# A change to a kernel

A Trainium2 kernel in raw Bass. Each change is traced through the code before it is run; then its result is given, and at the end why.

## The inputs

From the reference program:

~~~python
kernel_name = 'mk_lm_tower_d2_tok_ids2048_r4_e3a833'
~~~

The reference program's inputs, by name, type and shape:

~~~text
x: int32 [8, 512]
L0_tok_emb_table: float32 [50257, 128]
L0_tok_conv_w: float32 [128, 128, 3]
L0_tok_conv_b: float32 [128]
L0_tok_spos0: float32 [128, 128]
L0_tok_spos1: float32 [128, 128]
L0_attn_wq: float32 [512, 512]
L0_attn_wk: float32 [128, 512]
L0_attn_wv: float32 [128, 512]
L0_attn_wo: float32 [512, 512]
L0_ffn_ln_gamma: float32 [512]
L0_ffn_ln_beta: float32 [512]
L0_ffn_spline_bases: float32 [64, 8, 16]
L0_ffn_spline_slopes: float32 [64, 8, 16]
L0_ffn_output_scale: float32 [64]
L1_attn_W_qkv: float32 [1536, 512]
L1_attn_b_qkv: float32 [1536]
L1_attn_W_out: float32 [512, 512]
L1_attn_b_out: float32 [512]
L1_ffn_gate_w: float32 [512, 8]
L1_ffn_w1: float32 [8, 512, 256]
L1_ffn_b1: float32 [8, 256]
L1_ffn_w2: float32 [8, 256, 512]
L1_ffn_b2: float32 [8, 512]
L1_ffn_shared_w1: float32 [512, 512]
L1_ffn_shared_b1: float32 [512]
L1_ffn_shared_w2: float32 [512, 512]
L1_ffn_shared_b2: float32 [512]
~~~

## The kernel

This version passes the check below. Parts that the changes do not touch are left out, as marked.

~~~python
from contextlib import ExitStack
import numpy as np
import concourse.bass as bass
from concourse import mybir
F32 = mybir.dt.float32
F32R = mybir.dt.float32r
BF16 = mybir.dt.bfloat16
U32 = mybir.dt.uint32
ALU = mybir.AluOpType
ACT = mybir.ActivationFunctionType
AX = mybir.AxisListType
ds = bass.ds
P = 128
B = 8
T = 512
D = T
NT = T // P
E_CH = 128
TAPS = 3
EPS = 1e-5
NTILE, SLICE, GRID = 64, 8, 16
NCLUSTER = 8
BIG = 1e30
H0, G0, DH0 = 32, 4, 16
H1, DH1 = 16, 32
E, HID = 8, 256
LOOKUP = 2 * SLICE * GRID + 3
# ... lines 28 to 55 left out
def flat(ap):
    return ap.rearrange("p a n -> p (a n)")
class Attention:
    def __init__(self, nc, ctx, name, heads, dh, shared_keys, q_planes, k_planes):
# ... lines 60 to 64 left out
        def sem(n):
            return ctx.enter_context(nc.semaphore(f"{name}_{n}"))
        self.stored = sem("qk_stored")
# ... lines 68 to 86 left out
    def units(self, b, gp, x):
        return (b * self.pairs + gp) * 32 + x + 1
    def copies(self, b, gp, x):
        return (b * self.pairs + gp) * 16 + x // 4 * 2 + x % 2 + 1
    def groups(self, b, gp, x):
        return (b * self.pairs + gp) * 2 + x // 16 + 1
    def copied(self, x):
        return self.copied_v if x % 4 >= 2 else self.copied_a
def load_heads(sp, at, b, gp):
    for g2 in range(2):
        it = b * at.pairs + gp
        sp.wait_ge(at.qk_free, it * 2 + g2 + 1)
        for n, (qp, kp) in enumerate(((0, 0), (0, 1), (1, 0))):
            rows = slice(n * at.dh, (n + 1) * at.dh)
            heads = (gp * 2 + g2) * 4
            sp.dma_start(at.q[g2][rows].bitcast(F32), at.q_planes[ds(b * 2 + qp, 1), ds(heads, 4)]
                         .rearrange("a h d s -> d (a h) s")).then_inc(at.loaded[g2], 16)
            keys = gp * 2 + g2 if at.shared else heads
            sp.dma_start(at.k[g2][rows].bitcast(F32), at.k_planes[ds(b * 2 + kp, 1), ds(keys, at.nk)]
                         .rearrange("a h d s -> d (a h) s")).then_inc(at.loaded[g2], 16)
# ... lines 107 to 170 left out
def attend_act(act, at, ps, b, gp, first, steps):
    for s in steps:
        x = s
        if x < 32:
            g2, j, i = x // 16, x % 16 // 4, x % 4
            act.wait_ge(at.max, at.units(b, gp, x))
            if not first or x >= 4:
                act.wait_ge(at.probs_t, at.units(b, gp, x - 4))
            act.activation(at.p[i][:, 0:(i + 1) * P], ps[i][:, 0:(i + 1) * P], ACT.Exp,
                           bias=at.mx[:, x % 8:x % 8 + 1], scale=1.0,
                           accum_out=at.sums[:, g2, i, j:j + 1]).then_inc(at.probs, 1)
        x = s - 4
        if x < 32 and x % 4 < 2 and (not first or x >= 0):
            act.wait_ge(at.probs_t, at.units(b, gp, x))
            if not first or x >= 4:
                act.wait_ge(at.pv, at.units(b, gp, x - 4))
            act.copy(at.pt[x % 4][:, 0:(x % 4 + 1) * P],
                     ps[4 + x % 2][:, 0:(x % 4 + 1) * P]).then_inc(at.copied_a, 1)
def over_pairs(eng, at, steps):
    steps(0, True, range(32))
    if at.pairs > 2:
        with eng.Fori(1, at.pairs) as gp:
            steps(gp, False, range(32))
    else:
        steps(1, False, range(32))
    steps(at.pairs - 1, False, range(32, 40))
def carry_wait(eng, carried):
    eng.sem_inc(carried, 1)
class Norm:
    def __init__(self, ctx, nc, name, per):
        self.per = per
        self.carried = ctx.enter_context(nc.semaphore(f"{name}_carried"))
        self.var = ctx.enter_context(nc.semaphore(f"{name}_var"))
        self.rstd = ctx.enter_context(nc.semaphore(f"{name}_rstd"))
# ... lines 205 to 209 left out
def norm_dve(dve, link, nm, x, out, b, k):
    for t in range(NT):
        last = dve.bn_stats(nm.stats[:, t], x[:, t])
    link(last)
    carry_wait(dve, nm.carried)
    for t in range(NT):
        last = dve.bn_aggr(nm.mv[:, t], nm.stats[:, t])
    link(last)
    dve.tensor_scalar(nm.ve[:], nm.mv[:, :, 1], EPS, None, ALU.add).then_inc(nm.var, 1)
    dve.wait_ge(nm.rstd, b * nm.per + k + 1)
    for t in range(NT):
        last = dve.tensor_scalar(out[:, t], x[:, t], nm.mv[:, t, 0:1], nm.r[:, t:t + 1], ALU.subtract, ALU.mult)
    return last
def norm_pool(pool, nm, power, b, k):
    pool.wait_ge(nm.var, b * nm.per + k + 1)
    pool.tensor_tensor(nm.r[:], nm.ve[:], power[:, 0:NT], ALU.pow).then_inc(nm.rstd, 1)
def chain(eng, sem, base, done):
    def link(ins):
        done[0] += 1
        ins.then_inc(sem, 1)
        eng.wait_ge(sem, base + done[0])
    return link
def phase_one(nc, keep, a, scratch):
    with ExitStack() as ctx:
        def sb(name, shape, dt=F32):
            return ctx.enter_context(nc.sbuf_tensor("a_" + name, shape, dt))
        def sem(name):
            return ctx.enter_context(nc.semaphore("a_" + name))
        ps = [ctx.enter_context(nc.psum_tensor(f"a_ps{i}", [P, T], F32)) for i in range(8)]
        at = Attention(nc, ctx, "a_at", H0, DH0, True, scratch["q0"], scratch["k0"])
# ... lines 240 to 314 left out
        tok_ready = sem("tok_ready")
# ... lines 316 to 334 left out
        o_psum = sem("o_psum")
        xn_ready = sem("xn_ready")
        hn_ready = sem("hn_ready")
        hn_out = sem("hn_out")
# ... lines 339 to 341 left out
        h_used = sem("h_used")
        dve_chain = sem("dve_chain")
        DVE_STEPS = 24
        with nc.Block() as block:
            @block.sync
            def _(sp):
                sp.dma_start(ids[:], a["ids"]).then_inc(ids_in, 16)
                for n, (_, c, w) in enumerate(wparts):
                    sp.dma_start(raw[:, :, c:c + w], a[("wq", "wk", "wv", "wo")[n]]).then_inc(raw_in, 16)
                loads = [(square, a["c_square"]), (pe_t, a["c_pe"]), (convw, a["convw"]), (spos, a["spos"]),
                         (slopes, a["slopes_rows"]),
                         (small, a["c_small"].partition_broadcast(P)), (convb, a["convb"].partition_broadcast(P)),
                         (gamma, a["gamma"].partition_broadcast(P)), (beta, a["beta"].partition_broadcast(P))]
                for to, of in loads:
                    sp.dma_start(to[:], of).then_inc(consts, 16)
                assert len(loads) == 9
                with sp.Fori(0, B) as b:
                    for m in range(NT + 1):
                        sp.wait_ge(qlo_ready, b * 5 + m + 1)
                        for plane, half in enumerate((qh, ql)):
                            to = (scratch["q0"][ds(b * 2 + plane, 1), m * 8:(m + 1) * 8] if m < NT
                                  else scratch["k0"][ds(b * 2 + plane, 1)])
                            sp.dma_start(to.rearrange("a h d s -> (a h d) s"), half[:, m].bitcast(F32)).then_inc(at.stored, 16)
                    sp.wait_ge(at.stored, b * 160 + 160)
                    load_heads(sp, at, b, 0)
                    with sp.Fori(1, at.pairs) as gp:
                        load_heads(sp, at, b, gp)
                    sp.wait_ge(hn_ready, b + 1)
                    sp.dma_start(scratch["h1"][ds(b, 1)].rearrange("a p n -> (a p) n"),
                                 hn[:].rearrange("p t n -> p (t n)")).then_inc(hn_out, 16)
                sp.wait_ge(hn_out, B * 16)
            @block.gpsimd
            def _(pool):
                pool.memset(power[:], -0.5).then_inc(pool_set, 1)
                pool.wait_ge(pool_set, 1)
                pool.wait_ge(ids_in, 16)
                pool.wait_ge(consts, 9 * 16)
                with pool.Fori(0, B) as b:
                    pool.wait_ge(tok_ready, b * 2)
                    pool.tensor_copy(ids_now[:], ids[:, ds(b * NT, NT)]).then_inc(ids_set, 1)
                    pool.wait_ge(ids_set, b + 1)
                    carry_wait(pool, pool_carried)
                    for t in range(NT):
                        pool.indirect_dma_start(
                            out=emb[:, t], out_offset=None, in_=a["table"],
                            in_offset=bass.IndirectOffsetOnAxis(ap=ids_now[:, t:t + 1], axis=0)).then_inc(emb_in, 16)
                    for k in range(2):
                        norm_pool(pool, nm, power, b, k)
                    pool.wait_ge(xn_ready, b + 1)
                    pool.wait_ge(hn_out, b * 16)
                    pool.tensor_tensor(hn[:], h[:], x[:], ALU.add).then_inc(hn_ready, 1)
                    norm_pool(pool, nm, power, b, 2)
                    pool.wait_ge(xn2_ready, b + 1)
                    pool.tensor_tensor(xf[:], xf[:], gamma[:].unsqueeze(1).to_broadcast([P, NT, D]), ALU.mult).then_inc(xf_ready, 1)
                    pool.wait_ge(xf_ready, b * 2 + 1)
                    pool.tensor_tensor(xf[:], xf[:], beta[:].unsqueeze(1).to_broadcast([P, NT, D]), ALU.add).then_inc(xf_ready, 1)
            @block.scalar
            def _(act):
                act.wait_ge(raw_in, 64)
                for w, c, n in wparts:
                    act.activation(w[:], raw[:, :, c:c + n], ACT.Sign).then_inc(w_ready, 1)
                act.wait_ge(ssum_ready, 1)
                act.activation(ssign[:], ssum[:], ACT.Sign).then_inc(ssign_ready, 1)
                act.wait_ge(bf_ready, 5)
                with act.Fori(0, B) as b:
                    for z in range(2):
                        act.wait_ge(tmx_ready, b * 2 + z + 1)
                        if z == 0:
                            act.wait_ge(h_used, b)
                        for t in range(NT):
                            last = act.activation(texp[:, t], tok[z][:, t], ACT.Exp, bias=tmx[:, t:t + 1], scale=1.0,
                                                  accum_out=tsum[:, t:t + 1])
                        last.then_inc(texp_ready, 1)
                        act.wait_ge(tok_t, b * 2 + z + 1)
                        if z == 0:
                            act.copy(xpad[:, TAPS - 1:], ps[0][:]).then_inc(xpad_ready, 1)
                        act.copy(h[:, 2 * z], ps[0][:]).then_inc(h_built, 1)
                        act.wait_ge(ext_psum, b * 2 + z + 1)
                        act.copy(h[:, 2 * z + 1], ps[2][:]).then_inc(h_built, 1)
                    def upper(k):
                        for c in range(NT):
                            act.wait_ge(xt_psum, b * 8 + k * 4 + c + 1)
                            act.copy(xh[:, c], ps[c][:]).then_inc(hi_ready, 1)
                    upper(0)
                    act.wait_ge(at.stored, b * 160)
                    for m in range(NT + 1):
                        act.wait_ge(q_psum, b * 5 + m + 1)
                        act.activation(qh[:, m], ps[(4 + m) % 8][:], ACT.Copy,
                                       scale=wscale[:, 4:5] if m < NT else wscale[:, 1:2]).then_inc(qhi_ready, 1)
                    over_pairs(act, at, lambda gp, first, steps: attend_act(act, at, ps, b, gp, first, steps))
                    upper(1)
                    act.wait_ge(xf_ready, b * 2 + 2)
                    act.activation(sg[:], xf[:], ACT.Sign).then_inc(sg_ready, 1)
            @block.vector
            def _(dve):
                dve.memset(xpad[:, 0:TAPS - 1], 0.0).then_inc(bf_ready, 1)
                dve.memset(keep["best"][:], -BIG).then_inc(bf_ready, 1)
                dve.wait_ge(consts, 9 * 16)
                dve.tensor_copy(ident_b[:], ident).then_inc(bf_ready, 1)
# ... lines 441 to 459 left out
                with dve.Fori(0, B) as b:
                    steps = [0]
                    link = chain(dve, dve_chain, b * DVE_STEPS, steps)
                    for z in range(2):
                        if z == 0:
                            dve.wait_ge(emb_in, b * 64 + 64)
                            dve.scalar_tensor_tensor(tok[0][:], emb[:], float(np.sqrt(np.float32(E_CH))), pe_t[:],
                                                     ALU.mult, ALU.add).then_inc(tok_ready, 1)
                        else:
                            dve.wait_ge(conv_psum, b + 1)
                            dve.tensor_tensor(tok[1][:], ps[3][:].rearrange("p (t c) -> p t c", t=NT),
                                              convb[:].unsqueeze(1).to_broadcast([P, NT, P]), ALU.add).then_inc(tok_ready, 1)
                        dve.wait_ge(tok_ready, b * 2 + z + 1)
                        dve.tensor_reduce(tmx[:], tok[z][:], AX.X, ALU.max, negate=True).then_inc(tmx_ready, 1)
                        dve.wait_ge(texp_ready, b * 2 + z + 1)
                        link(dve.reciprocal(trs[:], tsum[:]))
# ... lines 476 to 530 left out
                        last = dve.tensor_reduce(cmax[:, k], cand[:, k].rearrange("p t n -> p n t"), AX.X, ALU.max)
                    link(last)
                    dve.tensor_tensor(keep["best"][:], keep["best"][:], cmax[:], ALU.max).then_inc(h_used, 1)
                    dve.wait_ge(h_used, b + 1)
                    assert steps[0] == DVE_STEPS
            @block.tensor
            def _(pe):
# ... lines 538 to 548 left out
                with pe.Fori(0, B) as b:
                    def turn(to, of, ready):
                        for t in range(NT):
                            last = pe.transpose(to[:, t * P:(t + 1) * P], of[:, t], ident)
                        last.then_inc(ready, 1)
                    pe.wait_ge(h_used, b)
                    for z in range(2):
                        pe.wait_ge(tok_ready, b * 2 + z + 1)
                        if z == 1:
                            pe.wait_ge(h_built, b * 4 + 2)
                        turn(ps[0], tok[z], tok_t)
# ... lines 560 to 570 left out
                    def turn_rows():
                        for c in range(NT):
                            for t in range(NT):
                                last = pe.transpose(ps[c][:, t * P:(t + 1) * P], x[:, t, c * P:(c + 1) * P], ident)
                            last.then_inc(xt_psum, 1)
                    def product(out, left, right, k):
                        for c in range(NT):
                            pe.wait_ge(lo_ready, b * 8 + k * 4 + c + 1)
                            for half, hf in enumerate((xh, xl)):
                                last = pe.matmul(out, left(hf, c), right(hf, c), start=(c + half == 0), stop=(c == NT - 1 and half == 1))
                        return last
# ... lines 582 to 599 left out
def phase_two(nc, keep, a, scratch):
    with ExitStack() as ctx:
        def sb(name, shape, dt=F32):
            return ctx.enter_context(nc.sbuf_tensor("b_" + name, shape, dt))
        def sem(name):
            return ctx.enter_context(nc.semaphore("b_" + name))
        ps = [ctx.enter_context(nc.psum_tensor(f"b_ps{i}", [P, T], F32)) for i in range(8)]
        at = Attention(nc, ctx, "b_at", H1, DH1, False, scratch["q1"], scratch["k1"])
# ... lines 608 to 610 left out
        NCELL = SLICE * GRID
        QK_SCALE = [float(DH1) ** -0.5, 1.0]
# ... lines 613 to 619 left out
        wqkv = sb("wqkv", [P, NT, 3 * D])
        wout = sb("wout", [P, NT, D])
# ... lines 622 to 661 left out
        spread = sem("spread")
        x_ready = sem("x_ready")
        xt_psum = sem("xt_psum")
        xt_even = sem("xt_even")
        xt_odd = sem("xt_odd")
# ... lines 667 to 673 left out
        o_psum = sem("o_psum")
        h2_ready = sem("h2_ready")
        h2_out = sem("h2_out")
        tile_stored = sem("tile_stored")
        dve_chain = sem("dve_chain")
        DVE_STEPS = 28
        with nc.Block() as block:
            @block.sync
            def _(sp):
                loads = [(square[:], a["c_square"]), (rope[:], a["c_rope"]), (wqkv[:], a["wqkv"]), (wout[:], a["wout"]),
                         (lookup[:, 0:2 * NCELL], a["splines"]), (lookup[:, 2 * NCELL + 2:], a["output_scale"]),
                         (small[:], a["c_small"].partition_broadcast(P)), (bqkv[:], a["bqkv"].partition_broadcast(P)),
                         (bout[:], a["bout"].partition_broadcast(P))]
                for to, of in loads:
                    sp.dma_start(to, of).then_inc(consts, 16)
                assert len(loads) == 9
                with sp.Fori(0, B) as b:
                    sp.wait_ge(h2_ready, b * 4)
                    sp.dma_start(h[:].rearrange("p t n -> p (t n)"),
                                 scratch["h1"][ds(b, 1)].rearrange("a p n -> (a p) n")).then_inc(h_in, 16)
                    for t in range(NT):
                        for s in range(2):
                            sp.wait_ge(qlo_ready, b * 8 + t * 2 + s + 1)
                            for plane, half in enumerate((half_h, half_l)):
                                to = scratch["q1" if s == 0 else "k1"][ds(b * 2 + plane, 1)]
                                sp.dma_start(to.rearrange("a (c h) d s -> (h d) (a c) s", c=4)[:, :, t * P:(t + 1) * P],
                                             half[s][:].bitcast(F32)).then_inc(at.stored, 16)
                        sp.wait_ge(at.stored, b * 256 + (t + 1) * 64)
                        sp.sem_inc(tile_stored, 1)
                    with sp.Fori(0, at.pairs) as gp:
                        load_heads(sp, at, b, gp)
                    sp.wait_ge(h2_ready, b * 4 + 4)
                    sp.dma_start(scratch["h2"][ds(b, 1)].rearrange("a p n -> (a p) n"),
                                 h2[:].rearrange("p t n -> p (t n)")).then_inc(h2_out, 16)
                sp.wait_ge(h2_out, B * 16)
            @block.gpsimd
            def _(pool):
                pool.memset(power[:], -0.5).then_inc(pool_set, 1)
                pool.wait_ge(pool_set, 1)
                pool.wait_ge(consts, 9 * 16)
                with pool.Fori(0, B) as b:
                    pool.wait_ge(delta_ready, b + 1)
                    pool.wait_ge(h2_out, b * 16)
                    for t in range(NT):
                        pool.tensor_tensor(h2[:, t].rearrange("p (n s) -> p n s", s=SLICE),
                                           oh[:, t].unsqueeze(2).to_broadcast([P, NTILE, SLICE]),
                                           delta[:, t].unsqueeze(1).to_broadcast([P, NTILE, SLICE]), ALU.mult).then_inc(spread, 1)
                    pool.wait_ge(h_in, b * 16 + 16)
                    pool.wait_ge(spread, b * 5 + 4)
                    pool.tensor_tensor(h2[:], h2[:], h[:], ALU.add).then_inc(spread, 1)
                    norm_pool(pool, nm, power, b, 0)
                    for t in range(NT):
                        pool.wait_ge(qkv_taken, b * 8 + t * 2 + 1)
                        src = qk[:].rearrange("p (n two d) -> p n two d", two=2, d=DH1 // 2)
                        dst = qk_sin[:].rearrange("p (n two d) -> p n two d", two=2, d=DH1 // 2)
                        for half in range(2):
                            pool.tensor_tensor(dst[:, :, half], src[:, :, 1 - half],
                                               rope[:, 1, t, half * 16:(half + 1) * 16].unsqueeze(1).to_broadcast([P, 2 * H1, 16]),
                                               ALU.mult).then_inc(rot_ready, 1)
                        pool.wait_ge(rope_ready, b * 4 + t + 1)
            @block.scalar
            def _(act):
                act.wait_ge(ready, 2)
                with act.Fori(0, B) as b:
                    act.wait_ge(oht_psum, b + 1)
                    act.copy(oht[:], ps[0][0:NTILE, :]).then_inc(oht_ready, 1)
                    for t in range(NT):
                        act.wait_ge(look_psum, b * 4 + t + 1)
                        act.copy(look[:, t], ps[1 + t][:, 0:LOOKUP]).then_inc(look_ready, 1)
                    def turned(k):
                        for c in (0, 2):
                            act.wait_ge(xt_psum, b * 8 + k * 4 + c + 1)
                            act.copy(xt[:, c], ps[c][:]).then_inc(xt_even, 1)
                    turned(0)
                    for t in range(NT):
                        for s in range(2):
                            act.wait_ge(qkt_psum, b * 8 + t * 2 + s + 1)
                            if s == 0:
                                act.wait_ge(tile_stored, b * 4 + t)
                            act.activation(half_h[s][:], ps[4 + s][:].rearrange("p (c n) -> p c n", c=4), ACT.Copy,
                                           scale=QK_SCALE[s]).then_inc(qhi_ready, 1)
                    over_pairs(act, at, lambda gp, first, steps: attend_act(act, at, ps, b, gp, first, steps))
                    turned(1)
            @block.vector
            def _(dve):
                dve.wait_ge(consts, 9 * 16)
                dve.tensor_copy(ident_b[:], ident).then_inc(ready, 1)
                dve.tensor_copy(mask_b[:], causal).then_inc(ready, 1)
                dve.wait_ge(best_t, 2)
# ... lines 763 to 765 left out
                with dve.Fori(0, B) as b:
                    steps = [0]
                    link = chain(dve, dve_chain, b * DVE_STEPS, steps)
                    dve.wait_ge(spread, b * 5)
                    dve.tensor_copy(xs[:], keep["slice"][:, ds(b * NT, NT)])
                    dve.tensor_copy(oh[:], keep["onehot"][:, ds(b * NT, NT)]).then_inc(oh_ready, 1)
                    dve.wait_ge(look_ready, b * 4 + 4)
# ... lines 773 to 798 left out
                    link(dve.tensor_tensor(u16[:], u16[:], bs[:, 0], ALU.add))
                    dve.tensor_tensor(delta[:], u16[:].rearrange("p (t s) -> p t s", t=NT),
                                      scale.unsqueeze(2).to_broadcast([P, NT, SLICE]), ALU.mult).then_inc(delta_ready, 1)
                    dve.wait_ge(spread, b * 5 + 5)
                    norm_dve(dve, link, nm, h2, x, b, 0).then_inc(x_ready, 1)
                    def turned(k):
                        for c in (1, 3):
                            dve.wait_ge(xt_psum, b * 8 + k * 4 + c + 1)
                            dve.tensor_copy(xt[:, c], ps[c][:]).then_inc(xt_odd, 1)
                    turned(0)
                    for t in range(NT):
# ... lines 810 to 825 left out
                    for t in range(NT):
                        dve.wait_ge(o_psum, b * 4 + t + 1)
                        link(dve.tensor_tensor(h2[:, t], ps[4 + t][:], h2[:, t], ALU.add))
                        dve.tensor_tensor(h2[:, t], h2[:, t], bout[:], ALU.add).then_inc(h2_ready, 1)
                    assert steps[0] == DVE_STEPS
            @block.tensor
            def _(pe):
                pe.wait_ge(consts, 9 * 16)
                for k in range(2):
                    pe.transpose(ps[k][0:NTILE, 0:P], keep["best"][:, k], ident).then_inc(best_t, 1)
                pe.wait_ge(lookup_ready, 2)
                pe.wait_ge(ready, 2)
                pe.sem_inc(at.qk_free, 2)
                with pe.Fori(0, B) as b:
                    pe.wait_ge(oh_ready, b + 1)
                    carry_wait(pe, pe_carried)
                    for t in range(NT):
                        last = pe.transpose(ps[0][0:NTILE, t * P:(t + 1) * P], oh[:, t], ident)
                    last.then_inc(oht_psum, 1)
                    pe.wait_ge(oht_ready, b + 1)
                    pe.wait_ge(h2_ready, b * 4)
                    for t in range(NT):
                        pe.matmul(ps[1 + t][:, 0:LOOKUP], oht[:, t * P:(t + 1) * P], lookup[:],
                                  start=True, stop=True).then_inc(look_psum, 1)
                    def turn_rows():
                        for c in range(NT):
                            for t in range(NT):
                                last = pe.transpose(ps[c][:, t * P:(t + 1) * P], x[:, t, c * P:(c + 1) * P], ident)
                            last.then_inc(xt_psum, 1)
                    def product(out, t, w, k):
                        for c in range(NT):
                            pe.wait_ge(xt_odd if c % 2 else xt_even, b * 4 + k * 2 + c // 2 + 1)
                            last = pe.matmul(out, xt[:, c, t * P:(t + 1) * P], w(c), start=(c == 0), stop=(c == NT - 1))
                        return last
                    pe.wait_ge(look_ready, b * 4 + 4)
                    pe.wait_ge(x_ready, b + 1)
                    turn_rows()
                    for t in range(NT):
                        if t == 0:
                            pe.wait_ge(xt_odd, b * 4 + 2)
                            pe.wait_ge(xt_even, b * 4 + 2)
                        else:
                            pe.wait_ge(qkv_taken, b * 8 + t * 2)
                        for s in range(3):
                            last = product(ps[1 + s][:], t, lambda c: wqkv[:, c, s * D:(s + 1) * D], 0)
                        last.then_inc(qkv_psum, 1)
                        pe.wait_ge(rope_ready, b * 4 + t + 1)
                        for s in range(2):
                            if t > 0:
                                pe.wait_ge(qlo_ready, b * 8 + t * 2 + s - 1)
                            for c in range(NT):
                                last = pe.transpose(ps[4 + s][:, c * P:(c + 1) * P], qk_cos[:, s * D + c * P:s * D + (c + 1) * P], ident)
                            last.then_inc(qkt_psum, 1)
                    pe.wait_ge(qlo_ready, b * 8 + 8)
                    over_pairs(pe, at, lambda gp, first, steps: attend_pe(pe, at, ps, v, ident, ident_b[:], mask_b[:], b, gp, first, steps))
                    pe.wait_ge(at.normed, b * at.pairs * 2 + at.pairs * 2)
                    turn_rows()
                    for t in range(NT):
                        product(ps[4 + t][:], t, lambda c: wout[:, c], 1).then_inc(o_psum, 1)
def phase_three(nc, a, scratch, out):
    with ExitStack() as ctx:
        def sb(name, shape, dt=F32):
            return ctx.enter_context(nc.sbuf_tensor("m_" + name, shape, dt))
        def sem(name):
            return ctx.enter_context(nc.semaphore("m_" + name))
        ps = [ctx.enter_context(nc.psum_tensor(f"m_ps{i}", [P, T], F32)) for i in range(8)]
# ... lines 892 to 930 left out
        xt_even = sem("xt_even")
        xt_odd = sem("xt_odd")
# ... lines 933 to 944 left out
        y_ready = sem("y_ready")
        y_out = sem("y_out")
        dve_chain = sem("dve_chain")
        DVE_STEPS = 12
        NH = 2 * E + NT
        NG = 2 * E
        with nc.Block() as block:
            @block.sync
            def _(sp):
                loads = [(ident[:], a["c_square"]), (pick[:], a["c_pick"]), (earlier[:].rearrange("p a b -> p (a b)"), a["c_earlier"].partition_broadcast(P)),
                         (gate_w[:], a["gate_w"]), (w1[:], a["w1"]), (w2[:], a["w2"]), (s1[:], a["s1"]), (s2[:], a["s2"]),
                         (b1[:], a["b1"]), (b2[0:E], a["b2"]), (b2[E:E + 1], a["sb2"])]
                for to, of in loads:
                    sp.dma_start(to, of).then_inc(consts, 16)
                assert len(loads) == 11
                with sp.Fori(0, B) as b:
                    sp.wait_ge(y_ready, b * 4)
                    sp.dma_start(h[0][:].rearrange("p t n -> p (t n)"),
                                 scratch["h2"][ds(b, 1)].rearrange("a p n -> (a p) n")).then_inc(h_in, 16)
                    sp.wait_ge(y_ready, b * 4 + 4)
                    sp.dma_start(out[ds(b, 1)].rearrange("a (t p) n -> p (a t) n", p=P), y[:]).then_inc(y_out, 16)
                sp.wait_ge(y_out, B * 16)
            @block.gpsimd
            def _(pool):
                pool.memset(power[:], -0.5).then_inc(pool_set, 1)
                pool.memset(euler[:], float(np.e)).then_inc(pool_set, 1)
                pool.wait_ge(pool_set, 2)
                with pool.Fori(0, B) as b:
                    norm_pool(pool, nm, power, b, 0)
                    pool.wait_ge(shifted_ready, b + 1)
                    pool.tensor_tensor(expo[:], euler[:], shifted[:], ALU.pow).then_inc(expo_ready, 1)
            @block.scalar
            def _(act):
                act.wait_ge(consts, 11 * 16)
                with act.Fori(0, B) as b:
                    for c in (0, 2):
                        act.wait_ge(xt_psum, b * 4 + c + 1)
                        act.copy(xt[:, c], ps[4 + c][:]).then_inc(xt_even, 1)
                    for n in range(NH):
                        act.wait_ge(hid_psum, b * NH + n + 1)
                        if n >= 3:
                            act.wait_ge(hid_used, b * NH + n - 2)
                        act.activation(act_out[n % 3][:], ps[4 + n % 2][:], ACT.Gelu, bias=b1[:, n:n + 1],
                                       scale=1.0).then_inc(hid_ready, 1)
            @block.vector
            def _(dve):
                dve.memset(gates_t[:], 1.0).then_inc(ones_set, 1)
                dve.wait_ge(ones_set, 1)
                dve.wait_ge(consts, 11 * 16)
                with dve.Fori(0, B) as b:
                    steps = [0]
                    link = chain(dve, dve_chain, b * DVE_STEPS, steps)
                    dve.wait_ge(h_in, b * 16 + 16)
                    norm_dve(dve, link, nm, h[0], x, b, 0).then_inc(x_ready, 1)
                    for c in (1, 3):
                        dve.wait_ge(xt_psum, b * 4 + c + 1)
                        dve.tensor_copy(xt[:, c], ps[4 + c][:]).then_inc(xt_odd, 1)
                    dve.wait_ge(logit_psum, b + 1)
                    link(dve.tensor_copy(logits[:], ps[4][:, 0:NT * E].rearrange("p (t e) -> p t e", t=NT)))
                    link(dve.tensor_reduce(best[:], logits[:], AX.X, ALU.max))
                    dve.tensor_tensor(shifted[:], logits[:], best[:].unsqueeze(2).to_broadcast([P, NT, E]),
                                      ALU.subtract).then_inc(shifted_ready, 1)
                    mine = logits[:].unsqueeze(3).to_broadcast([P, NT, E, E])
                    theirs = logits[:].unsqueeze(2).to_broadcast([P, NT, E, E])
                    dve.tensor_tensor(above[:].rearrange("p (t e) f -> p t e f", t=NT), theirs, mine, ALU.is_gt)
                    link(dve.tensor_tensor(equal[:].rearrange("p (t e) f -> p t e f", t=NT), theirs, mine, ALU.is_equal))
                    link(dve.tensor_tensor(equal[:].rearrange("p (t e) f -> p t (e f)", t=NT),
                                           equal[:].rearrange("p (t e) f -> p t (e f)", t=NT),
                                           earlier[:].rearrange("p e f -> p (e f)").unsqueeze(1).to_broadcast([P, NT, E * E]), ALU.mult))
                    link(dve.tensor_tensor(above[:], above[:], equal[:], ALU.add))
                    link(dve.tensor_reduce(rank[:], above[:], AX.X, ALU.add))
                    link(dve.tensor_scalar(chosen[:], rank[:], 2.0, None, ALU.is_lt))
                    dve.wait_ge(expo_ready, b + 1)
                    link(dve.tensor_tensor(gates[:].rearrange("p t e -> p (t e)"), expo[:].rearrange("p t e -> p (t e)"), chosen[:], ALU.mult))
                    link(dve.tensor_reduce(total[:], gates[:], AX.X, ALU.add))
                    link(dve.reciprocal(rtotal[:], total[:]))
                    dve.tensor_tensor(gates[:], gates[:], rtotal[:].unsqueeze(2).to_broadcast([P, NT, E]), ALU.mult).then_inc(gates_ready, 1)
                    dve.wait_ge(gates_psum, b + 1)
                    dve.tensor_copy(gates_t[0:E, :], ps[5][0:E, :]).then_inc(gates_t_ready, 1)
                    for n in range(NG):
                        dve.wait_ge(gate_psum, b * E + n // 2 + 1)
                        dve.wait_ge(hid_ready, b * NH + n + 1)
                        if n >= 3:
                            dve.wait_ge(hid_used, b * NH + n - 2)
                        dve.tensor_tensor(gated[n % 3][:], ps[6 + n // 2 % 2][:], act_out[n % 3][:], ALU.mult).then_inc(gated_ready, 1)
                    dve.wait_ge(y_out, b * 16)
                    dve.wait_ge(y_psum, b + 1)
                    for t in range(NT):
                        dve.tensor_tensor(y[:, t], ps[t][:], h[0][:, t], ALU.add).then_inc(y_ready, 1)
                    assert steps[0] == DVE_STEPS
            @block.tensor
            def _(pe):
                pe.wait_ge(ones_set, 1)
                pe.wait_ge(consts, 11 * 16)
                with pe.Fori(0, B) as b:
                    pe.wait_ge(x_ready, b + 1)
                    for c in range(NT):
                        for t in range(NT):
                            last = pe.transpose(ps[4 + c][:, t * P:(t + 1) * P], x[:, t, c * P:(c + 1) * P], ident[:, 0])
                        last.then_inc(xt_psum, 1)
                    pe.wait_ge(xt_even, b * 2 + 2)
                    pe.wait_ge(xt_odd, b * 2 + 2)
                    for t in range(NT):
                        for c in range(NT):
                            last = pe.matmul(ps[4][:, t * E:(t + 1) * E], xt[:, c, t * P:(t + 1) * P], gate_w[:, c],
                                             start=(c == 0), stop=(c == NT - 1))
                    last.then_inc(logit_psum, 1)
                    pe.wait_ge(gates_ready, b + 1)
                    carry_wait(pe, pe_carried)
                    for t in range(NT):
                        last = pe.transpose(ps[5][0:E, t * P:(t + 1) * P], gates[:, t], ident[:, 0])
                    last.then_inc(gates_psum, 1)
                    pe.wait_ge(gates_t_ready, b + 1)
                    pe.wait_ge(y_ready, b * 4)
                    def hidden(n):
                        if n % 2 == 0 and n < NG:
                            if n >= 4:
                                pe.wait_ge(gated_ready, b * NG + n - 2)
                            pe.matmul(ps[6 + n // 2 % 2][:], pick[:, n // 2 * P:(n // 2 + 1) * P], gates_t[0:E, :],
                                      start=True, stop=True).then_inc(gate_psum, 1)
                        if n >= 2:
                            pe.wait_ge(hid_ready, b * NH + n - 1)
                        for c in range(NT):
                            w = w1[:, c, n * P:(n + 1) * P] if n < NG else s1[:, c, (n - NG) * P:(n - NG + 1) * P]
                            last = pe.matmul(ps[4 + n % 2][:], w, xt[:, c], start=(c == 0), stop=(c == NT - 1))
                        last.then_inc(hid_psum, 1)
                    def output(n):
                        if n < NG:
                            pe.wait_ge(gated_ready, b * NG + n + 1)
                        else:
                            pe.wait_ge(hid_ready, b * NH + n + 1)
                        for t in range(NT):
                            left = (gated if n < NG else act_out)[n % 3][:, t * P:(t + 1) * P]
                            right = w2[:, n] if n < NG else s2[:, n - NG]
                            last = pe.matmul(ps[t][:], left, right, start=False, stop=(n == NH - 1))
                        last.then_inc(hid_used, 1)
                        return last
                    for t in range(NT):
                        pe.matmul(ps[t][:], gates_t[:, t * P:(t + 1) * P], b2[:], start=True, stop=False)
                    hidden(0)
                    for n in range(1, NH):
                        hidden(n)
                        output(n - 1)
                    output(NH - 1)
                    pe.matmul(ps[7][:, 0:P], ident[:, 0], ident[:, 0], start=True, stop=True).then_inc(y_psum, 1)
def program(nc, a, out):
    def dram(name, shape):
        return nc.dram_tensor(name, shape, F32).ap()
# ... lines 1093 to 1097 left out
    with ExitStack() as ctx:
        keep = {n: ctx.enter_context(nc.sbuf_tensor("keep_" + n, s, F32)) for n, s in (
# ... lines 1100 to 1107 left out
    def rows(w):
        return w.reshape(-1, P, w.shape[-1]).transpose(1, 0, 2)
# ... lines 1110 to 1134 left out
def kernel(**inputs):
# ... lines 1136 to 1140 left out
    a = {n[3:]: nc.dram_tensor(n, v.shape, mybir.dt.from_np(v.dtype), kind="ExternalInput").ap() for n, v in arrays.items()}
    out = nc.dram_tensor("out", (B, D, T), F32, kind="ExternalOutput").ap()
# ... lines 1143 to 1145 left out
~~~

## The check

Each version is built for the chip and then run in the instruction-level simulator with its race detector on. The run must end, and the outputs must be finite and agree with the reference within bounds. A version can fail by a data race, a semaphore race, a deadlock, NaN or inf, wrong values, a read of memory that it has not written, or a refusal by the build. The simulator fills memory that was never written with NaN and refuses most reads of bytes that still belong to an earlier tile. The race detector takes semaphore waits and drains, with what follows from them, as order. Queue order serves between TensorE's matmuls and transposes, except in the row-tile case below; on another engine it does not order a compute instruction's write after an earlier compute instruction's read, whatever the distance. It also counts as data races, when nothing orders them, two engines on one PSUM bank and 32-partition quadrant, reads included; two matmuls from different row tiles of one tiling mode into one bank and quadrant; and two Pool instructions in which different Q7 cores both read or both write the same 16 partitions, the cores being counted from each operand's start partition. A wait on an engine's compute instruction covers its earlier compute instructions. Most reads of SBUF or PSUM bytes last written under another tensor's name are refused, padding included.

## Change 1, to the kernel above

~~~diff
--- before.py
+++ after.py
@@ -345,6 +345,8 @@
         with nc.Block() as block:
             @block.sync
             def _(sp):
+                sp.sem_inc(at.stored, 1)
+                sp.sem_inc(hn_out, 1)
                 sp.dma_start(ids[:], a["ids"]).then_inc(ids_in, 16)
                 for n, (_, c, w) in enumerate(wparts):
                     sp.dma_start(raw[:, :, c:c + w], a[("wq", "wk", "wv", "wo")[n]]).then_inc(raw_in, 16)
@@ -362,14 +364,14 @@
                             to = (scratch["q0"][ds(b * 2 + plane, 1), m * 8:(m + 1) * 8] if m < NT
                                   else scratch["k0"][ds(b * 2 + plane, 1)])
                             sp.dma_start(to.rearrange("a h d s -> (a h d) s"), half[:, m].bitcast(F32)).then_inc(at.stored, 16)
-                    sp.wait_ge(at.stored, b * 160 + 160)
+                    sp.wait_ge(at.stored, b * 160 + 160 + 1)
                     load_heads(sp, at, b, 0)
                     with sp.Fori(1, at.pairs) as gp:
                         load_heads(sp, at, b, gp)
                     sp.wait_ge(hn_ready, b + 1)
                     sp.dma_start(scratch["h1"][ds(b, 1)].rearrange("a p n -> (a p) n"),
                                  hn[:].rearrange("p t n -> p (t n)")).then_inc(hn_out, 16)
-                sp.wait_ge(hn_out, B * 16)
+                sp.wait_ge(hn_out, B * 16 + 1)
             @block.gpsimd
             def _(pool):
                 pool.memset(power[:], -0.5).then_inc(pool_set, 1)
@@ -377,7 +379,7 @@
                 pool.wait_ge(ids_in, 16)
                 pool.wait_ge(consts, 9 * 16)
                 with pool.Fori(0, B) as b:
-                    pool.wait_ge(tok_ready, b * 2)
+                    pool.wait_ge(tok_ready, b * 2 + 1)
                     pool.tensor_copy(ids_now[:], ids[:, ds(b * NT, NT)]).then_inc(ids_set, 1)
                     pool.wait_ge(ids_set, b + 1)
                     carry_wait(pool, pool_carried)
@@ -388,7 +390,7 @@
                     for k in range(2):
                         norm_pool(pool, nm, power, b, k)
                     pool.wait_ge(xn_ready, b + 1)
-                    pool.wait_ge(hn_out, b * 16)
+                    pool.wait_ge(hn_out, b * 16 + 1)
                     pool.tensor_tensor(hn[:], h[:], x[:], ALU.add).then_inc(hn_ready, 1)
                     norm_pool(pool, nm, power, b, 2)
                     pool.wait_ge(xn2_ready, b + 1)
@@ -407,7 +409,7 @@
                     for z in range(2):
                         act.wait_ge(tmx_ready, b * 2 + z + 1)
                         if z == 0:
-                            act.wait_ge(h_used, b)
+                            act.wait_ge(h_used, b + 1)
                         for t in range(NT):
                             last = act.activation(texp[:, t], tok[z][:, t], ACT.Exp, bias=tmx[:, t:t + 1], scale=1.0,
                                                   accum_out=tsum[:, t:t + 1])
@@ -423,7 +425,7 @@
                             act.wait_ge(xt_psum, b * 8 + k * 4 + c + 1)
                             act.copy(xh[:, c], ps[c][:]).then_inc(hi_ready, 1)
                     upper(0)
-                    act.wait_ge(at.stored, b * 160)
+                    act.wait_ge(at.stored, b * 160 + 1)
                     for m in range(NT + 1):
                         act.wait_ge(q_psum, b * 5 + m + 1)
                         act.activation(qh[:, m], ps[(4 + m) % 8][:], ACT.Copy,
@@ -434,6 +436,8 @@
                     act.activation(sg[:], xf[:], ACT.Sign).then_inc(sg_ready, 1)
             @block.vector
             def _(dve):
+                dve.sem_inc(tok_ready, 1)
+                dve.sem_inc(h_used, 1)
                 dve.memset(xpad[:, 0:TAPS - 1], 0.0).then_inc(bf_ready, 1)
                 dve.memset(keep["best"][:], -BIG).then_inc(bf_ready, 1)
                 dve.wait_ge(consts, 9 * 16)
@@ -469,7 +473,7 @@
                             dve.wait_ge(conv_psum, b + 1)
                             dve.tensor_tensor(tok[1][:], ps[3][:].rearrange("p (t c) -> p t c", t=NT),
                                               convb[:].unsqueeze(1).to_broadcast([P, NT, P]), ALU.add).then_inc(tok_ready, 1)
-                        dve.wait_ge(tok_ready, b * 2 + z + 1)
+                        dve.wait_ge(tok_ready, b * 2 + z + 1 + 1)
                         dve.tensor_reduce(tmx[:], tok[z][:], AX.X, ALU.max, negate=True).then_inc(tmx_ready, 1)
                         dve.wait_ge(texp_ready, b * 2 + z + 1)
                         link(dve.reciprocal(trs[:], tsum[:]))
@@ -531,7 +535,7 @@
                         last = dve.tensor_reduce(cmax[:, k], cand[:, k].rearrange("p t n -> p n t"), AX.X, ALU.max)
                     link(last)
                     dve.tensor_tensor(keep["best"][:], keep["best"][:], cmax[:], ALU.max).then_inc(h_used, 1)
-                    dve.wait_ge(h_used, b + 1)
+                    dve.wait_ge(h_used, b + 1 + 1)
                     assert steps[0] == DVE_STEPS
             @block.tensor
             def _(pe):
@@ -551,9 +555,9 @@
                         for t in range(NT):
                             last = pe.transpose(to[:, t * P:(t + 1) * P], of[:, t], ident)
                         last.then_inc(ready, 1)
-                    pe.wait_ge(h_used, b)
+                    pe.wait_ge(h_used, b + 1)
                     for z in range(2):
-                        pe.wait_ge(tok_ready, b * 2 + z + 1)
+                        pe.wait_ge(tok_ready, b * 2 + z + 1 + 1)
                         if z == 1:
                             pe.wait_ge(h_built, b * 4 + 2)
                         turn(ps[0], tok[z], tok_t)
@@ -680,6 +684,8 @@
         with nc.Block() as block:
             @block.sync
             def _(sp):
+                for credited in (at.stored, h2_out, tile_stored):
+                    sp.sem_inc(credited, 1)
                 loads = [(square[:], a["c_square"]), (rope[:], a["c_rope"]), (wqkv[:], a["wqkv"]), (wout[:], a["wout"]),
                          (lookup[:, 0:2 * NCELL], a["splines"]), (lookup[:, 2 * NCELL + 2:], a["output_scale"]),
                          (small[:], a["c_small"].partition_broadcast(P)), (bqkv[:], a["bqkv"].partition_broadcast(P)),
@@ -688,7 +694,7 @@
                     sp.dma_start(to, of).then_inc(consts, 16)
                 assert len(loads) == 9
                 with sp.Fori(0, B) as b:
-                    sp.wait_ge(h2_ready, b * 4)
+                    sp.wait_ge(h2_ready, b * 4 + 1)
                     sp.dma_start(h[:].rearrange("p t n -> p (t n)"),
                                  scratch["h1"][ds(b, 1)].rearrange("a p n -> (a p) n")).then_inc(h_in, 16)
                     for t in range(NT):
@@ -698,28 +704,29 @@
                                 to = scratch["q1" if s == 0 else "k1"][ds(b * 2 + plane, 1)]
                                 sp.dma_start(to.rearrange("a (c h) d s -> (h d) (a c) s", c=4)[:, :, t * P:(t + 1) * P],
                                              half[s][:].bitcast(F32)).then_inc(at.stored, 16)
-                        sp.wait_ge(at.stored, b * 256 + (t + 1) * 64)
+                        sp.wait_ge(at.stored, b * 256 + (t + 1 + 1) * 64)
                         sp.sem_inc(tile_stored, 1)
                     with sp.Fori(0, at.pairs) as gp:
                         load_heads(sp, at, b, gp)
-                    sp.wait_ge(h2_ready, b * 4 + 4)
+                    sp.wait_ge(h2_ready, b * 4 + 4 + 1)
                     sp.dma_start(scratch["h2"][ds(b, 1)].rearrange("a p n -> (a p) n"),
                                  h2[:].rearrange("p t n -> p (t n)")).then_inc(h2_out, 16)
-                sp.wait_ge(h2_out, B * 16)
+                sp.wait_ge(h2_out, B * 16 + 1)
             @block.gpsimd
             def _(pool):
+                pool.sem_inc(spread, 1)
                 pool.memset(power[:], -0.5).then_inc(pool_set, 1)
                 pool.wait_ge(pool_set, 1)
                 pool.wait_ge(consts, 9 * 16)
                 with pool.Fori(0, B) as b:
                     pool.wait_ge(delta_ready, b + 1)
-                    pool.wait_ge(h2_out, b * 16)
+                    pool.wait_ge(h2_out, b * 16 + 1)
                     for t in range(NT):
                         pool.tensor_tensor(h2[:, t].rearrange("p (n s) -> p n s", s=SLICE),
                                            oh[:, t].unsqueeze(2).to_broadcast([P, NTILE, SLICE]),
                                            delta[:, t].unsqueeze(1).to_broadcast([P, NTILE, SLICE]), ALU.mult).then_inc(spread, 1)
                     pool.wait_ge(h_in, b * 16 + 16)
-                    pool.wait_ge(spread, b * 5 + 4)
+                    pool.wait_ge(spread, b * 5 + 4 + 1)
                     pool.tensor_tensor(h2[:], h2[:], h[:], ALU.add).then_inc(spread, 1)
                     norm_pool(pool, nm, power, b, 0)
                     for t in range(NT):
@@ -749,13 +756,14 @@
                         for s in range(2):
                             act.wait_ge(qkt_psum, b * 8 + t * 2 + s + 1)
                             if s == 0:
-                                act.wait_ge(tile_stored, b * 4 + t)
+                                act.wait_ge(tile_stored, b * 4 + t + 1)
                             act.activation(half_h[s][:], ps[4 + s][:].rearrange("p (c n) -> p c n", c=4), ACT.Copy,
                                            scale=QK_SCALE[s]).then_inc(qhi_ready, 1)
                     over_pairs(act, at, lambda gp, first, steps: attend_act(act, at, ps, b, gp, first, steps))
                     turned(1)
             @block.vector
             def _(dve):
+                dve.sem_inc(h2_ready, 1)
                 dve.wait_ge(consts, 9 * 16)
                 dve.tensor_copy(ident_b[:], ident).then_inc(ready, 1)
                 dve.tensor_copy(mask_b[:], causal).then_inc(ready, 1)
@@ -766,7 +774,7 @@
                 with dve.Fori(0, B) as b:
                     steps = [0]
                     link = chain(dve, dve_chain, b * DVE_STEPS, steps)
-                    dve.wait_ge(spread, b * 5)
+                    dve.wait_ge(spread, b * 5 + 1)
                     dve.tensor_copy(xs[:], keep["slice"][:, ds(b * NT, NT)])
                     dve.tensor_copy(oh[:], keep["onehot"][:, ds(b * NT, NT)]).then_inc(oh_ready, 1)
                     dve.wait_ge(look_ready, b * 4 + 4)
@@ -799,7 +807,7 @@
                     link(dve.tensor_tensor(u16[:], u16[:], bs[:, 0], ALU.add))
                     dve.tensor_tensor(delta[:], u16[:].rearrange("p (t s) -> p t s", t=NT),
                                       scale.unsqueeze(2).to_broadcast([P, NT, SLICE]), ALU.mult).then_inc(delta_ready, 1)
-                    dve.wait_ge(spread, b * 5 + 5)
+                    dve.wait_ge(spread, b * 5 + 5 + 1)
                     norm_dve(dve, link, nm, h2, x, b, 0).then_inc(x_ready, 1)
                     def turned(k):
                         for c in (1, 3):
@@ -843,7 +851,7 @@
                         last = pe.transpose(ps[0][0:NTILE, t * P:(t + 1) * P], oh[:, t], ident)
                     last.then_inc(oht_psum, 1)
                     pe.wait_ge(oht_ready, b + 1)
-                    pe.wait_ge(h2_ready, b * 4)
+                    pe.wait_ge(h2_ready, b * 4 + 1)
                     for t in range(NT):
                         pe.matmul(ps[1 + t][:, 0:LOOKUP], oht[:, t * P:(t + 1) * P], lookup[:],
                                   start=True, stop=True).then_inc(look_psum, 1)
@@ -852,9 +860,8 @@
                             for t in range(NT):
                                 last = pe.transpose(ps[c][:, t * P:(t + 1) * P], x[:, t, c * P:(c + 1) * P], ident)
                             last.then_inc(xt_psum, 1)
-                    def product(out, t, w, k):
+                    def product(out, t, w):
                         for c in range(NT):
-                            pe.wait_ge(xt_odd if c % 2 else xt_even, b * 4 + k * 2 + c // 2 + 1)
                             last = pe.matmul(out, xt[:, c, t * P:(t + 1) * P], w(c), start=(c == 0), stop=(c == NT - 1))
                         return last
                     pe.wait_ge(look_ready, b * 4 + 4)
@@ -867,7 +874,7 @@
                         else:
                             pe.wait_ge(qkv_taken, b * 8 + t * 2)
                         for s in range(3):
-                            last = product(ps[1 + s][:], t, lambda c: wqkv[:, c, s * D:(s + 1) * D], 0)
+                            last = product(ps[1 + s][:], t, lambda c: wqkv[:, c, s * D:(s + 1) * D])
                         last.then_inc(qkv_psum, 1)
                         pe.wait_ge(rope_ready, b * 4 + t + 1)
                         for s in range(2):
@@ -880,8 +887,10 @@
                     over_pairs(pe, at, lambda gp, first, steps: attend_pe(pe, at, ps, v, ident, ident_b[:], mask_b[:], b, gp, first, steps))
                     pe.wait_ge(at.normed, b * at.pairs * 2 + at.pairs * 2)
                     turn_rows()
-                    for t in range(NT):
-                        product(ps[4 + t][:], t, lambda c: wout[:, c], 1).then_inc(o_psum, 1)
+                    pe.wait_ge(xt_odd, b * 4 + 4)
+                    pe.wait_ge(xt_even, b * 4 + 4)
+                    for t in range(NT):
+                        product(ps[4 + t][:], t, lambda c: wout[:, c]).then_inc(o_psum, 1)
 def phase_three(nc, a, scratch, out):
     with ExitStack() as ctx:
         def sb(name, shape, dt=F32):
@@ -951,6 +960,7 @@
         with nc.Block() as block:
             @block.sync
             def _(sp):
+                sp.sem_inc(y_out, 1)
                 loads = [(ident[:], a["c_square"]), (pick[:], a["c_pick"]), (earlier[:].rearrange("p a b -> p (a b)"), a["c_earlier"].partition_broadcast(P)),
                          (gate_w[:], a["gate_w"]), (w1[:], a["w1"]), (w2[:], a["w2"]), (s1[:], a["s1"]), (s2[:], a["s2"]),
                          (b1[:], a["b1"]), (b2[0:E], a["b2"]), (b2[E:E + 1], a["sb2"])]
@@ -958,12 +968,12 @@
                     sp.dma_start(to, of).then_inc(consts, 16)
                 assert len(loads) == 11
                 with sp.Fori(0, B) as b:
-                    sp.wait_ge(y_ready, b * 4)
+                    sp.wait_ge(y_ready, b * 4 + 1)
                     sp.dma_start(h[0][:].rearrange("p t n -> p (t n)"),
                                  scratch["h2"][ds(b, 1)].rearrange("a p n -> (a p) n")).then_inc(h_in, 16)
-                    sp.wait_ge(y_ready, b * 4 + 4)
+                    sp.wait_ge(y_ready, b * 4 + 4 + 1)
                     sp.dma_start(out[ds(b, 1)].rearrange("a (t p) n -> p (a t) n", p=P), y[:]).then_inc(y_out, 16)
-                sp.wait_ge(y_out, B * 16)
+                sp.wait_ge(y_out, B * 16 + 1)
             @block.gpsimd
             def _(pool):
                 pool.memset(power[:], -0.5).then_inc(pool_set, 1)
@@ -988,6 +998,7 @@
                                        scale=1.0).then_inc(hid_ready, 1)
             @block.vector
             def _(dve):
+                dve.sem_inc(y_ready, 1)
                 dve.memset(gates_t[:], 1.0).then_inc(ones_set, 1)
                 dve.wait_ge(ones_set, 1)
                 dve.wait_ge(consts, 11 * 16)
@@ -1027,7 +1038,7 @@
                         if n >= 3:
                             dve.wait_ge(hid_used, b * NH + n - 2)
                         dve.tensor_tensor(gated[n % 3][:], ps[6 + n // 2 % 2][:], act_out[n % 3][:], ALU.mult).then_inc(gated_ready, 1)
-                    dve.wait_ge(y_out, b * 16)
+                    dve.wait_ge(y_out, b * 16 + 1)
                     dve.wait_ge(y_psum, b + 1)
                     for t in range(NT):
                         dve.tensor_tensor(y[:, t], ps[t][:], h[0][:, t], ALU.add).then_inc(y_ready, 1)
@@ -1055,7 +1066,7 @@
                         last = pe.transpose(ps[5][0:E, t * P:(t + 1) * P], gates[:, t], ident[:, 0])
                     last.then_inc(gates_psum, 1)
                     pe.wait_ge(gates_t_ready, b + 1)
-                    pe.wait_ge(y_ready, b * 4)
+                    pe.wait_ge(y_ready, b * 4 + 1)
                     def hidden(n):
                         if n % 2 == 0 and n < NG:
                             if n >= 4:
~~~

### Trace

**Step 1. Hunks in order.**
- Phase one, sync: `sp.sem_inc(at.stored, 1)` and `sp.sem_inc(hn_out, 1)` are added; the waits on them become `b * 160 + 160 + 1` and `B * 16 + 1`.
- Phase one, gpsimd: `tok_ready` wait becomes `b * 2 + 1`; `hn_out` wait becomes `b * 16 + 1`.
- Phase one, scalar: `h_used` wait `b + 1`; `at.stored` wait `b * 160 + 1`.
- Phase one, vector: `sem_inc` on `tok_ready` and `h_used`; its own waits on both rise by 1.
- Phase one, tensor: `h_used` and `tok_ready` waits rise by 1.
- Phase two, sync: a loop adds 1 to `at.stored`, `h2_out`, `tile_stored`; `h2_ready` waits rise by 1; `at.stored` wait goes from `(t + 1) * 64` to `(t + 1 + 1) * 64`; the final `h2_out` wait rises by 1.
- Phase two, gpsimd: `spread` credited; `h2_out` and `spread` waits rise by 1.
- Phase two, scalar: `tile_stored` wait becomes `b * 4 + t + 1`.
- Phase two, vector: `h2_ready` credited; `spread` waits rise by 1.
- Phase two, tensor: `h2_ready` wait rises by 1; `product` loses its `k` and its wait; two waits on `xt_odd`/`xt_even` precede the second product loop.
- Phase three: `y_out` and `y_ready` credited, their waits raised by 1.

**Step 2. Phase one, `at.stored` and `hn_out`.** Per batch the DMAs give 5 × 2 × 16 = 160. With the credit, the total after batch 0 is 161, and SP asks for 0 + 160 + 1 = 161. After batch 3 it is 641, and SP at b = 3 asks 480 + 161 = 641. At b = 7 both are 1281. ACT asks 1 at b = 0 and 161 at b = 1. Could a partial DMA sum meet ACT's wait of 1 in place of the credit? The DMAs wait for `qlo_ready`, which follows `qh` and therefore ACT's own passage of that wait, so at b = 0 only the credit can be there. `hn_out` goes 1, 17, …, 129; the Pool asks `b * 16 + 1`, and SP ends on 129. These agree.

**Step 3. Phase one, `tok_ready`.** DVE credits 1, then adds two per batch. The Pool at b = 0 asks 1, at b = 1 asks 3, at b = 7 asks 15; the values after b batches are 1 + 2b. DVE at b = 0 asks 2 then 3 after its own increments, which gives 2 and 3. PE asks the same. Can the credit and the first increment change places? The first increment follows `emb_in`, which follows the Pool's wait on the credit, so no.

**Step 4. Phase one, `h_used`.** The credit gives 1; one increment per batch gives b + 1 at entry to batch b. ACT and PE ask `b + 1`, and DVE asks `b + 2` at its end. The counts are 1 at entry to b = 0, 4 at b = 3 and 8 at b = 7. Lines 476 to 530 are partly left out, and any wait there is unseen. The printed lines agree.

**Step 5. Phase two, `at.stored`.** Does the raised wait match one credit? The lines are:

`for credited in (at.stored, h2_out, tile_stored): sp.sem_inc(credited, 1)`

then per t, per s of 2 and per plane of 2, a DMA with `.then_inc(at.stored, 16)`. That is 4 × 16 = 64 per t. The wait after it is `sp.wait_ge(at.stored, b * 256 + (t + 1 + 1) * 64)`.

At b = 0, t = 0 the semaphore reaches at most 1 + 64 = 65, while the wait asks 0 + 2 × 64 = 128. The extra 1 sits inside the multiplication, so the wait asks for a whole further tile, not for one more unit.

**Step 6. Can anything else supply the missing 63?** The next four increments belong to t = 1, and they are issued by SP itself, behind this wait in the same instruction stream. `load_heads` increments `at.loaded`, not `at.stored`, and it also stands behind the wait. Phase one's `Attention` is created with name `a_at` and this one with `b_at`, so `f"{name}_{n}"` gives a different semaphore. The printed code of the Pool, ACT, DVE and PE in phase two has no increment of `at.stored`. The Trainium skill's debugging page names an unsatisfiable semaphore wait as a usual source of a kernel hang, and this one is of that kind.

The later trips would not help even if reached: at b = 0, t = 3 the wait asks 320 against 257; at b = 7, t = 3 it asks 1792 + 320 = 2112 against 1 + 2048 = 2049.

**Step 7. What stalls with SP.** SP does reach the wait. At b = 0 `h2_ready` ≥ 1 is met by DVE's credit, and `h_in` is loaded. The `qlo_ready` waits for t = 0 are 1 and 2, fed through ACT, whose `tile_stored` wait at t = 0 asks 1 and is met by SP's credit. For t = 1 ACT asks `tile_stored` ≥ 2, which only `sp.sem_inc(tile_stored, 1)` after the blocked wait can give. ACT stops there, PE follows through `qlo_ready`, and `load_heads` is never issued. SP therefore stays blocked for ever on batch 0.

**Step 8. Remaining phase two places.** `spread` gives 1 + 5b at entry; DVE asks `b * 5 + 1`, the Pool asks 5 after four increments, and DVE then asks 6. `h2_out` goes 1, 17, …, 129, and the end asks 129. `h2_ready` goes 1, 5, …; SP asks 1 and 5, and PE asks `b * 4 + 1`. These agree.

For `product`, the first call set is covered by `xt_odd` and `xt_even` ≥ `b * 4 + 2` at t = 0, which subsumes the removed 1 and 2. The second set waits for `b * 4 + 4` on both, subsuming 3 and 4. The removed waits lose no order.

**Step 9. Phase three.** `y_ready` is 1 + 4b; SP asks `b * 4 + 1` and then `b * 4 + 5`, and PE asks `b * 4 + 1`. `y_out` goes 1, 17, …, 129, matching `b * 16 + 1` and `B * 16 + 1`. No miscount appears.

**Step 10. Forecast.** Every credit is balanced by a raise of one except the phase two `at.stored` wait, which is raised by 64 against a credit of 1. That wait is unsatisfiable on every schedule at b = 0, t = 0. Nothing in the printed lines fails before it, as phase one's counts agree. The run is expected to stop with SP waiting for 128 at a count of 65.

Verdict before the run: it deadlocks (chance of passing: 2 in 100).

### Result

The version deadlocked.

~~~text
DeadlockException: Deadlock detected!
simulate(): machine quiescent with 10 timeline(s) still parked — deadlock:
  Core 0: SP waits for an instruction of its own.
  The program has branches, so an instruction said to be still to come may never run.
  Core 0: SP is stuck at I-3017 (EventSemaphore, just before kernel.py:705): b_at_qk_stored (Sem160) is 65 and must be >= 128. SP I-2999 (DMACopy, kernel.py:705) adds 16 on each pass of its loop, and SP is stuck in that loop at I-3017; 15 more instructions would add to it.
  Core 0: PE is stuck at I-4498 (RegisterAlu, just before kernel.py:884): b_rope_ready (Sem197) is 2 and must be >= 3. DVE I-3880 (TensorTensor, kernel.py:827) adds 1 on each pass of its loop, and DVE is stuck in that loop at I-3904; 3 more instructions would add to it.
  Core 0: PL is stuck at I-3205 (TensorTensor, kernel.py:737): b_qkv_taken (Sem195) is 4 and must be >= 5. DVE I-3870 (TensorTensor, kernel.py:820) adds 1 on each pass of its loop, and DVE is stuck in that loop at I-3904; 7 more instructions would add to it.
  Core 0: DVE is stuck at I-3904 (TensorScalarPtr, kernel.p
~~~

## Trying a fix

Steps 5 to 7 already found it. The message's SP I-3017, with `b_at_qk_stored` at 65 and 128 required, is the wait at b = 0, t = 0. The repair must place the single credit outside the multiplication by 64; the credit itself can stay.

~~~diff
--- before.py
+++ after.py
@@ -705,5 +705,5 @@
                                 sp.dma_start(to.rearrange("a (c h) d s -> (h d) (a c) s", c=4)[:, :, t * P:(t + 1) * P],
                                              half[s][:].bitcast(F32)).then_inc(at.stored, 16)
-                        sp.wait_ge(at.stored, b * 256 + (t + 1 + 1) * 64)
+                        sp.wait_ge(at.stored, b * 256 + (t + 1) * 64 + 1)
                         sp.sem_inc(tile_stored, 1)
                     with sp.Fori(0, at.pairs) as gp:
~~~

The wait now asks 65 at b = 0, t = 0 and 2049 at b = 7, t = 3, exactly the credit plus the DMAs issued by then. SP can then add to `tile_stored` and release ACT. No later store is issued before its wait passes, so the exact count admits none. The remaining risk is an unseen wait on a credited semaphore, or a fault in phase three, which the deadlock kept from running; the printed counts there agree. Chance of passing: 93 in 100.

The patched version passed the check.

The run confirms that this one-line patch clears the deadlock and that the other printed counts hold to the end; the patched version was not run on a chip. The patch cures the fault: the wait again counts exactly the stores issued so far plus the credit, with no more order than before. It gives up nothing of the change, the credits and the reworked `product` included, and no other printed place needs mending.

## Why change 1 failed

The rule that decides the case is in the code: a wait cannot be met by increments issued after it on the same engine. One credit shifts every later count by one unit, so a wait that already asked for all that can arrive before it passes may rise by one unit and no more. Before the change, `b * 256 + (t + 1) * 64` asked just what the stores in front of it supplied. A chip would hang too (not run).

The trace in hindsight. Step 5 decided it, and step 6 closed the search for another source. Step 7 is false in "PE follows through `qlo_ready`": the message has PE at `b_rope_ready`, 2 against 3, so in t = 2 before that trip's `qlo_ready` waits; the t = 1 waits there ask 1 and 2, which the t = 0 pass supplies. Step 4 calls lines 476 to 530 partly left out, but the page leaves out all of them; it rightly left them open.

To carry over. When a semaphore gets a starting credit, a wait on it keeps its meaning if its other increments are ordered behind the credit and the wait asks for the credit plus the count that it asked for before; a 1 added inside a multiplied term raises the wait by the whole multiplier.
